# A change to a kernel

A Trainium2 kernel in raw Bass for eight cores. Each change is traced through the code before it is run; then its result is given, and at the end why.

## The inputs

From the reference program:

~~~python
kernel_name = 'mk_sandwich_d1_jaxref_1024_d296aa'
def setup_inputs(seed: int = 0):
    np.random.seed(seed)
    _w = jnp.asarray
    def _L0_attn_setup():
        import jax, jax.numpy as jnp
        import numpy as np
        D = 1024
        H = 16
        S = 2048
        B = 2
        LN_EPS = 1e-05
        key = jax.random.key(seed)
        ks = jax.random.split(key, 8)
        x = jax.random.normal(ks[0], (B, S, D), dtype=jnp.float32)
        W_w = jax.random.normal(ks[1], (3 * D, D), dtype=jnp.float32) * 0.02
        W_b = jnp.zeros((3 * D,), dtype=jnp.float32)
        proj_w = jax.random.normal(ks[2], (D, D), dtype=jnp.float32) * 0.02
        proj_b = jnp.zeros((D,), dtype=jnp.float32)
        ln_g = jnp.ones((D,), dtype=jnp.float32)
        ln_b = jnp.zeros((D,), dtype=jnp.float32)
        rpb = jax.random.normal(ks[3], (2 * S - 1, H), dtype=jnp.float32)
        return {'x': x, 'W_w': W_w, 'W_b': W_b, 'proj_w': proj_w, 'proj_b': proj_b, 'ln_g': ln_g, 'ln_b': ln_b, 'rpb': rpb}
    _L0_attn_in = _L0_attn_setup()
    def _L0_ffn_setup():
        import jax, jax.numpy as jnp
        import numpy as np
        HIDDEN = 1024
        INNER = 4096
        def _weight_quant(w):
            scale = 1.0 / jnp.clip(jnp.mean(jnp.abs(w)), 1e-05)
            wq = jnp.clip(jnp.round(w * scale), -1.0, 1.0) / scale
            return w + jax.lax.stop_gradient(wq - w)
        def _act_quant(x):
            scale = 127.0 / jnp.clip(jnp.max(jnp.abs(x), axis=-1, keepdims=True), 1e-05)
            xq = jnp.clip(jnp.round(x * scale), -128.0, 127.0) / scale
            return x + jax.lax.stop_gradient(xq - x)
        def _bitlinear(x, w):
            return jnp.einsum('bsi,oi->bso', _act_quant(x), _weight_quant(w))
        key = jax.random.key(seed)
        k0, k1, k2, k3 = jax.random.split(key, 4)
        x = jax.random.normal(k0, (4, 2048, HIDDEN), dtype=jnp.float32)
        w_gate = jax.random.normal(k1, (INNER, HIDDEN), dtype=jnp.float32) / np.sqrt(HIDDEN)
        w_up = jax.random.normal(k2, (INNER, HIDDEN), dtype=jnp.float32) / np.sqrt(HIDDEN)
        w_down = jax.random.normal(k3, (HIDDEN, INNER), dtype=jnp.float32) / np.sqrt(INNER)
        return {'x': x, 'w_gate': w_gate, 'w_up': w_up, 'w_down': w_down}
    _L0_ffn_in = _L0_ffn_setup()
    _d = {
        "L0_attn_x": _L0_attn_in["x"],
        "L0_attn_W_w": _L0_attn_in["W_w"],
        "L0_attn_W_b": _L0_attn_in["W_b"],
        "L0_attn_proj_w": _L0_attn_in["proj_w"],
        "L0_attn_proj_b": _L0_attn_in["proj_b"],
        "L0_attn_ln_g": _L0_attn_in["ln_g"],
        "L0_attn_ln_b": _L0_attn_in["ln_b"],
        "L0_attn_rpb": _L0_attn_in["rpb"],
        "L0_ffn_w_gate": _L0_ffn_in["w_gate"],
        "L0_ffn_w_up": _L0_ffn_in["w_up"],
        "L0_ffn_w_down": _L0_ffn_in["w_down"],
    }
    _x0 = _d["L0_attn_x"]
    _d["L0_attn_x"] = jax.random.normal(jax.random.fold_in(jax.random.key(seed), 1), (8, 2048, 1024), dtype=_x0.dtype)
    del _x0
    return _d
~~~

## The kernel

This version passes the check below. Parts that the changes do not touch are left out, as marked.

~~~python
import numpy as np
from contextlib import ExitStack
import concourse.bass as bass
import concourse.mybir as mybir
from concourse.ap import AP
from concourse.bass_utils import run_bass_kernel_spmd
from concourse.alu_op_type import AluOpType
F32 = mybir.dt.float32
BF16 = mybir.dt.bfloat16
F8 = mybir.dt.float8e4
I32 = mybir.dt.int32
AF = mybir.ActivationFunctionType
AX = mybir.AxisListType
OP = AluOpType
D = 1024
H = 16
INNER = 4096
S = 2048
NT = S // 128
NP = H // 2
R = 2 * S - 1
NEG = -1.0e30
GROUPS = [(hp, qd, kt) for hp in range(NP) for qd in range(4) for kt in range(4 * qd + 4)]
NG = len(GROUPS)
PER_PAIR = NG // NP
LAG = 2
def first_of_quarter(gg):
    return GROUPS[gg][2] == 0
def last_of_quarter(gg):
    return GROUPS[gg][2] == 4 * GROUPS[gg][1] + 3
def quarter_of(gg):
    return GROUPS[gg][0] * 4 + GROUPS[gg][1]
def end_of_quarter(q):
    return PER_PAIR * (q // 4) + (4, 12, 24, 40)[q % 4]
def columns(gg):
    _, qd, kt = GROUPS[gg]
    j = max(0, kt - 4 * qd)
# ... lines 38 to 44 stand in the diff
def units_by(gg):
    return U_EARLY + (NU - U_EARLY) * _COLS[gg + 1] // _COLS[NG]
def group_of_unit(u):
    return min(gg for gg in range(NG) if units_by(gg) > u)
def small_uses():
    order, at = [], {}
    for f in range(4):
        order += [("q", 0, f), ("k", 0, f)]
    ready = {m: group_of_unit(32 * (UNITS.index(("sum", m)) + 1) - 1) + 4 for m in range(3)}
    for gg in range(NG):
        if last_of_quarter(gg):
            hp, qd, _ = GROUPS[gg]
            at[gg] = len(order)
# ... lines 58 to 64 stand in the diff
    return order, at
SMALL, SMALL_AT = small_uses()
def small_index(kind, a, b):
    return SMALL.index((kind, a, b))
class Own:
    def __init__(self, sem):
        self.sem = sem
        self.n = 0
    def inc(self, ins):
        self.n += 1
        ins.then_inc(self.sem, 1)
    def wait(self, E):
        E.wait_ge(self.sem, self.n)
def build():
    nc = bass.Bass("TRN2", target_bir_lowering=False)
# ... lines 80 to 86 stand in the diff
    projb_row = din("projb_row", [1, D])
    lng_row = din("lng_row", [1, D])
    lnb_row = din("lnb_row", [1, D])
    rpbmt = din("rpbmt", [H * R])
    wgT = din("wgT", [D, INNER])
# ... lines 92 to 98 stand in the diff
    wu_dram = nc.dram_tensor("wu_q", [D, INNER], F8, kind="Internal").ap()
    wd_dram = nc.dram_tensor("wd_q", [INNER, D], F8, kind="Internal").ap()
    st = ExitStack()
    with st:
        def sem(nm):
            return st.enter_context(nc.semaphore(nm))
# ... lines 105 to 118 stand in the diff
                                                 sem("v_mv2"), sem("p_rs2"))
        v_x1, v_mv3, p_rs3, v_sx, a_xi, v_xq = (sem("v_x1"), sem("v_mv3"), sem("p_rs3"), sem("v_sx"),
                                                sem("a_xi"), sem("v_xq"))
        t_tr, a_tr = sem("t_tr"), sem("a_tr")
        t_gu, a_silu, v_prod, v_sg, a_gi, v_gq = (sem("t_gu"), sem("a_silu"), sem("v_prod"), sem("v_sg"),
                                                  sem("a_gi"), sem("v_gq"))
        v_mvo, p_rso, a_o, p_fin, s_out = sem("v_mvo"), sem("p_rso"), sem("a_o"), sem("p_fin"), sem("s_out")
        place, offset = {}, {}
        def region(start, parts):
            for nm, shape, dt, size in parts:
                n = size * int(np.prod(shape[1:]))
                start = (start + 31) // 32 * 32
                place[nm] = nc.alloc_sbuf_tensor_at(nm, shape, dt, offset=start)
                offset[nm] = start
# ... lines 133 to 139 stand in the diff
            ("wsum", [128, 3], F32, 4), ("mw", [128, 3], F32, 4), ("th", [128, 3], F32, 4), ("nth", [128, 3], F32, 4),
            ("mv1", [128, 2], F32, 4), ("rs1", [128, 1], F32, 4), ("mv2", [128, 2], F32, 4), ("rs2", [128, 1], F32, 4),
# ... lines 142 to 145 left out
        e1 = region(e0, [("oT", [128, NP, S], BF16, 2), ("wproj_bf", [128, 8, D], BF16, 2)])
        e2 = region(e1, [("wg_sb", [128, 8, INNER], F8, 1)])
# ... lines 148 to 157 stand in the diff
                         ("x1b", [128, 3, D], F32, 4), ("xq_tm", [128, D], BF16, 2), ("xq_fm", [128, 2, 8, 128], BF16, 2),
                         ("gu", [128, INNER], F32, 4), ("g_act", [128, 2, 512], BF16, 2), ("gq_tm", [128, 2, D], BF16, 2),
                         ("gq_fm", [128, 32, 128], BF16, 2), ("ob", [128, D], F32, 4),
# ... lines 161 to 164 left out
        (id_bf, j_bf, ones_bf, ones_f, wb_sb, wbq_sb, neghalf, mask_sb) = (place[n] for n in (
            "id_bf", "j_bf", "ones_bf", "ones_f", "wb_sb", "wbq_sb", "neghalf", "mask_sb"))
        (mvx, rsx, nbx, st6, wacc, wsum, mw, th, nth) = (place[n] for n in (
            "mvx", "rsx", "nbx", "st6", "wacc", "wsum", "mw", "th", "nth"))
        (mv1, rs1, mv2, rs2, mv3, rs3, c2, sx, rsg, rsu) = (place[n] for n in (
            "mv1", "rs1", "mv2", "rs2", "mv3", "rs3", "c2", "sx", "rsg", "rsu"))
        (mx, mg, sg, rsd, mvo, rso, bo, to) = (place[n] for n in ("mx", "mg", "sg", "rsd", "mvo", "rso", "bo", "to"))
        (oT, wproj_bf, wg_sb, x_sb, wv_bf, xn_fm, wu_sb, v_sb, k_sb, w2) = (place[n] for n in (
            "oT", "wproj_bf", "wg_sb", "x_sb", "wv_bf", "xn_fm", "wu_sb", "v_sb", "k_sb", "w2"))
        (p_sb, wqk_bf, osb, rec, chunk, c1, stage, xn_bf, bv_bc) = (place[n] for n in (
            "p_sb", "wqk_bf", "osb", "rec", "chunk", "c1", "stage", "xn_bf", "bv_bc"))
# ... lines 176 to 180 left out
        with ExitStack() as m:
            ps_v = [psum(m, f"ps_v{i}", [128, D]) for i in range(2)]
            ps_tr = [psum(m, f"ps_tr{i}", [128, D], BF16) for i in range(2)]
            ps_sm = [psum(m, f"ps_sm{i}", [128, 512]) for i in range(2)]
        with ExitStack() as m:
            ps_s = [psum(m, f"ps_s{i}", [128, 2, 512]) for i in range(2)]
            ps_o = psum(m, "ps_o", [128, 512])
            ps_den = psum(m, "ps_den", [128, 512])
        with ExitStack() as m:
            ps_g = [psum(m, f"ps_g{i}", [128, 512]) for i in range(2)]
            ps_u = [psum(m, f"ps_u{i}", [128, 512]) for i in range(2)]
            ps_dn = psum(m, "ps_dn", [128, D])
            ps_pj = psum(m, "ps_pj", [128, 512])
# ... lines 194 to 199 stand in the diff
            return u - 128
        def row_block(mat, i):
            if mat == 2:
# ... lines 203 to 208 left out
        def sync_program(E):
            for t in range(4):
                E.dma_start(out=x_sb[:, t, :], in_=x_in[t * 128:(t + 1) * 128, :]).then_inc(l_x[t], 16)
            E.dma_start(out=wb_sb[:], in_=wb_pc).then_inc(l_const, 16)
            E.dma_start(out=mask_sb[:], in_=mask_in).then_inc(l_const, 16)
            E.dma_start(out=bv_bc[:], in_=AP(wbv_row.tensor, 0, [[0, 128], [1, D]])).then_inc(l_bv, 16)
# ... lines 215 to 258 stand in the diff
            E.dma_start(out=b_bc[:], in_=AP(lnb_row.tensor, 0, [[0, 128], [1, D]])).then_inc(l_bc, 16)
            def load_down(pi):
# ... lines 261 to 284 left out
            store_out(NT - 1)
            E.wait_ge(s_out, 16 * NT)
# ... lines 287 to 308 stand in the diff
                own.inc(E.tensor_scalar(rsx[:, t:t + 1], mvx[:, t, 1:2], 1e-5, None, OP.add))
                own.wait(E)
                own.inc(E.tensor_tensor(rsx[:, t:t + 1], rsx[:, t:t + 1], neghalf[:], OP.pow))
                own.wait(E)
# ... lines 313 to 330 stand in the diff
                own.wait(E)
                E.tensor_tensor(rs[:], rs[:], neghalf[:], OP.pow).then_inc(done, 1)
            def rstd_out(t):
                E.wait_ge(v_mvo, t + 1)
                own.inc(E.tensor_tensor(to[:], mvo[:, 1:2], rsd[:, t:t + 1], OP.mult))
                own.wait(E)
                own.inc(E.tensor_tensor(to[:], to[:], rsd[:, t:t + 1], OP.mult))
                own.wait(E)
                own.inc(E.tensor_scalar(to[:], to[:], 1e-5, None, OP.add))
                own.wait(E)
                own.inc(E.tensor_tensor(to[:], to[:], neghalf[:], OP.pow))
                own.wait(E)
                own.inc(E.tensor_tensor(rso[:], to[:], rsd[:, t:t + 1], OP.mult))
                own.wait(E)
                own.inc(E.tensor_tensor(to[:], mvo[:, 0:1], rso[:], OP.mult))
                own.wait(E)
                E.tensor_tensor(bo[:], c2[:, t:t + 1], to[:], OP.subtract).then_inc(p_rso, 1)
            def add_residual(t):
                E.wait_ge(a_o, t + 1)
                E.tensor_tensor(ob[:], ob[:], x1b[:, t % 3, :], OP.add).then_inc(p_fin, 1)
            def add_bias(t):
                if t < NT:
                    E.wait_ge(a_xpb, t + 1)
                    E.tensor_tensor(yb[:], yb[:], pb_bc[:], OP.add).then_inc(p_xpb, 1)
            E.wait_ge(l_bc, 48)
            add_bias(0)
            for t in range(-1, NT + 2):
# ... lines 358 to 360 left out
                if t + 1 < NT:
                    rstd(t + 1, mv1, rs1, v_mv1, p_rs1)
                    rstd(t + 1, mv2, rs2, v_mv2, p_rs2)
# ... lines 364 to 370 stand in the diff
                if t >= 2:
                    E.wait_ge(a_xtr, t - 1)
                for c in range(8):
                    mm = E.transpose(ps_tr[t % 2][:, c * 128:(c + 1) * 128], xn_bf[:, t % 2, c * 128:(c + 1) * 128], id_bf[:])
                mm.then_inc(t_xtr, 1)
            def values(t):
                if t == 0:
                    E.wait_ge(l_wv, 16 * 8)
# ... lines 379 to 381 left out
                for kc in range(8):
                    for fh in range(2):
                        mm = E.matmul(ps_v[t % 2][:, fh * 512:(fh + 1) * 512], xn_fm[:, kc, t * 128:(t + 1) * 128],
                                      wv_bf[:, kc, fh * 512:(fh + 1) * 512], start=(kc == 0), stop=(kc == 7))
                mm.then_inc(t_v, 1)
# ... lines 387 to 402 stand in the diff
                transpose_x(t)
                if t >= 4 and t % 4 == 0:
# ... lines 405 to 412 left out
            def scores(gg):
                hp, qd, kt = GROUPS[gg]
                n, j = columns(gg)
                q0 = qd * 512 + j
                b0 = q0 - kt * 128
                if gg < 2:
                    E.wait_ge(v_v, NT)
# ... lines 420 to 434 stand in the diff
                quarter = quarter_of(gg)
                E.wait_ge(a_exp, gg + 1)
                if kt == 0:
                    if quarter == 0:
# ... lines 439 to 453 stand in the diff
                if gg >= LAG:
                    weigh_values(gg - LAG)
                    if last_of_quarter(gg - LAG):
                        for n in SMALL_AT[gg - LAG]:
                            small(n)
            def project(t, fh):
# ... lines 460 to 462 left out
                for hp in range(NP):
                    mm = E.matmul(ps_pj[:], oT[:, hp, t * 128:(t + 1) * 128], wproj_bf[:, hp, fh * 512:(fh + 1) * 512],
                                  start=(hp == 0), stop=(hp == NP - 1))
                mm.then_inc(t_pj, 1)
            def transpose_xq(t):
                E.wait_ge(v_xq, t + 1)
                E.wait_ge(a_tr, place_xq(t))
                for c in range(8):
                    mm = E.transpose(ps_t3[:, c * 128:(c + 1) * 128], xq_tm[:, c * 128:(c + 1) * 128], id_bf[:])
                mm.then_inc(t_tr, 1)
            def transpose_gu(t, j):
                E.wait_ge(v_gq, 4 * t + j + 1)
                E.wait_ge(a_tr, place_gu(t, j))
                for c in range(8):
                    mm = E.transpose(ps_t3[:, c * 128:(c + 1) * 128], gq_tm[:, j % 2, c * 128:(c + 1) * 128], id_bf[:])
                mm.then_inc(t_tr, 1)
            def gate_up(t, k):
# ... lines 480 to 488 left out
                for kc in range(8):
                    mm = E.matmul(ps_u[k % 2][:], xq_fm[:, t % 2, kc, :], wu_sb[:, kc, k * 512:(k + 1) * 512],
                                  start=(kc == 0), stop=(kc == 7))
                mm.then_inc(t_gu, 1)
            def down(t, i):
# ... lines 494 to 498 left out
                for kc in range(4 * i, 4 * i + 4):
                    for fh in range(2):
                        mm = E.matmul(ps_dn[:, fh * 512:(fh + 1) * 512], gq_fm[:, kc, :],
                                      wd_sb[:, pi % 4, kc - 4 * i, fh * 512:(fh + 1) * 512],
# ... lines 503 to 510 stand in the diff
            E.wait_ge(l_wu, 32)
# ... lines 512 to 518 stand in the diff
                        gate_up(t, k)
# ... lines 520 to 528 left out
        def vector_program(E):
            own = Own(v_own)
            E.memset(ones_f[:], 1.0)
            E.memset(ones_bf[:], 1.0).then_inc(v_set, 1)
            def stats_x(t):
# ... lines 534 to 536 left out
                own.wait(E)
                E.bn_aggr(mvx[:, t, :], st6[:, t % 2, :]).then_inc(v_mvx, 1)
            def norm_x(t):
# ... lines 540 to 542 left out
                E.tensor_scalar(xn_bf[:, t % 2, :], x_sb[:, t % 4, :], mvx[:, t, 0:1], rsx[:, t:t + 1],
                                OP.subtract, OP.mult).then_inc(v_xn, 1)
            def keep_values(t):
                E.wait_ge(t_v, t + 1)
# ... lines 547 to 596 stand in the diff
                    stats_x(t + 1)
# ... lines 598 to 644 stand in the diff
                if fh == 0:
                    E.wait_ge(p_xpb, t + 1)
                E.tensor_tensor(yb[:, cols], ps_pj[:], yb[:, cols], OP.add).then_inc(v_y, 1)
            def row_stats(of, mv, done):
                E.bn_stats(st6[:, 0, 0:6], of[:, 0:512])
                own.inc(E.bn_stats(st6[:, 0, 6:12], of[:, 512:1024]))
                own.wait(E)
# ... lines 652 to 655 left out
            def norm_y(t):
                E.wait_ge(p_rs1, t + 1)
                own.inc(E.scalar_tensor_tensor(yb[:], yb[:], mv1[:, 0:1], g_bc[:], OP.subtract, OP.mult))
                own.wait(E)
                own.inc(E.scalar_tensor_tensor(yb[:], yb[:], rs1[:], b_bc[:], OP.mult, OP.add))
                own.wait(E)
                row_stats(yb, mv2, v_mv2)
            def residual(t):
# ... lines 664 to 668 left out
                E.scalar_tensor_tensor(x1b[:, t % 3, :], yb[:], rs2[:], xr[:], OP.mult, OP.add).then_inc(v_x1, 1)
                E.wait_ge(v_x1, t + 1)
                row_stats(x1b[:, t % 3, :], mv3, v_mv3)
            def scale_x1(t):
# ... lines 673 to 675 left out
                own.wait(E)
                own.inc(E.reduce_max(s1, yb[:], axis=AX.X, apply_absolute_value=True))
                own.wait(E)
                own.inc(E.tensor_scalar(s1, s1, 1e-5, None, OP.max))
                own.wait(E)
                E.scalar_tensor_tensor(rsg[:, t:t + 1], s1, 1.0 / 127.0, mw[:, 0:1], OP.mult, OP.mult)
                own.inc(E.scalar_tensor_tensor(rsu[:, t:t + 1], s1, 1.0 / 127.0, mw[:, 1:2], OP.mult, OP.mult))
                own.wait(E)
                own.inc(E.reciprocal(s1, s1))
                own.wait(E)
                E.tensor_scalar(s1, s1, 127.0, None, OP.mult).then_inc(v_sx, 1)
# ... lines 687 to 691 left out
            def product(t, k):
# ... lines 693 to 695 left out
                E.tensor_tensor(gu[:, k * 512:(k + 1) * 512], g_act[:, k % 2, :], ps_u[k % 2][:], OP.mult).then_inc(v_prod, 1)
# ... lines 697 to 701 left out
            def scale_gu(t):
                own.wait(E)
                own.inc(E.reduce_max(mg[:, 0:1], mx[:, t % 2, :], axis=AX.X))
                own.wait(E)
                own.inc(E.tensor_scalar(mg[:, 1:2], mg[:, 0:1], rsu[:, t:t + 1], 1e-5, OP.mult, OP.max))
                own.wait(E)
                E.scalar_tensor_tensor(rsd[:, t:t + 1], mg[:, 1:2], 1.0 / 127.0, mw[:, 2:3], OP.mult, OP.mult)
                own.inc(E.reciprocal(mg[:, 0:1], mg[:, 1:2]))
                own.wait(E)
                E.scalar_tensor_tensor(sg[:, t:t + 1], mg[:, 0:1], 127.0, rsu[:, t:t + 1], OP.mult, OP.mult).then_inc(v_sg, 1)
# ... lines 712 to 731 left out
            for t in range(NT + 2):
# ... lines 733 to 769 left out
                if t < NT:
# ... lines 771 to 773 left out
                    round_gu(t, 0)
# ... lines 775 to 802 stand in the diff
                E.wait_ge(l_xr, 16 * (t + 1))
                if t:
                    E.wait_ge(v_xq, t)
                E.activation(yb[:], xr[:], AF.Identity, bias=nbx[:, t:t + 1], scale=rsx[:, t:t + 1]).then_inc(a_xpb, 1)
            def integers_x(t):
                E.wait_ge(v_sx, t + 1)
                E.activation(yb_i[:], yb[:], AF.Identity, scale=sx[:, t:t + 1]).then_inc(a_xi, 1)
# ... lines 810 to 821 left out
            def silu(t, k):
# ... lines 823 to 826 left out
                E.activation(g_act[:, k % 2, :], ps_g[k % 2][:], AF.Silu, scale=rsg[:, t:t + 1]).then_inc(a_silu, 1)
            def integers_gu(t, j):
                if j == 0:
                    E.wait_ge(v_sg, t + 1)
                cols = slice(j * 1024, (j + 1) * 1024)
                E.activation(gu_i[:, cols], gu[:, cols], AF.Identity, scale=sg[:, t:t + 1]).then_inc(a_gi, 1)
            def scale_out(t):
# ... lines 834 to 836 left out
                E.activation(ob[:], ps_dn[:], AF.Identity, bias=bo[:], scale=rso[:]).then_inc(a_o, 1)
# ... lines 838 to 862 left out
        with nc.Block() as block:
            @block.tensor
            def _(E):
                tensor_program(E)
            @block.vector
            def _(E):
                vector_program(E)
            @block.scalar
            def _(E):
                scalar_program(E)
            @block.gpsimd
            def _(E):
                gpsimd_program(E)
            @block.sync
            def _(E):
# ... lines 878 to 880 left out
def _host_inputs(L0_attn_W_w, L0_attn_W_b, L0_attn_proj_w, L0_attn_proj_b,
                 L0_attn_ln_g, L0_attn_ln_b, L0_attn_rpb,
                 L0_ffn_w_gate, L0_ffn_w_up, L0_ffn_w_down):
    f = np.asarray
    Ww = f(L0_attn_W_w, dtype=np.float32)
# ... lines 886 to 892 stand in the diff
        "projb_row": np.ascontiguousarray(f(L0_attn_proj_b, dtype=np.float32).reshape(1, 1024)),
        "lng_row": np.ascontiguousarray(f(L0_attn_ln_g, dtype=np.float32).reshape(1, 1024)),
        "lnb_row": np.ascontiguousarray(f(L0_attn_ln_b, dtype=np.float32).reshape(1, 1024)),
        "rpbmt": np.ascontiguousarray(rpb[::-1, :].T).reshape(-1),
        "wgT": np.ascontiguousarray(f(L0_ffn_w_gate, dtype=np.float32).T),
# ... lines 898 to 906 stand in the diff
           L0_attn_ln_g, L0_attn_ln_b, L0_attn_rpb, L0_ffn_w_gate, L0_ffn_w_up,
           L0_ffn_w_down):
    x = np.asarray(L0_attn_x, dtype=np.float32)
# ... lines 910 to 923 left out
~~~

## The check

Each version is built for the chip and then run in the instruction-level simulator with its race detector on. The run must end, and the outputs must be finite and agree with the reference within bounds. A version can fail by a data race, a semaphore race, a deadlock, NaN or inf, wrong values, a read of memory that it has not written, or a refusal by the build. The simulator fills memory that was never written with NaN and refuses most reads of bytes that still belong to an earlier tile.

## Change 1, to the kernel above

~~~diff
--- before.py
+++ after.py
@@ -38,7 +38,7 @@
     return 512 - 128 * j, 128 * j
 UNITS = [("sum", 0), ("sum", 1), ("sum", 2), ("quant", 0), ("quant", 1), ("quant", 2)]
 NU = 32 * len(UNITS)
-U_EARLY = 8
+U_EARLY = 10
 _COLS = [0]
 for _g in range(NG):
     _COLS.append(_COLS[-1] + columns(_g)[0])
@@ -58,7 +58,7 @@
             if hp + 1 < NP:
                 order += [("q", hp + 1, qd), ("k", hp + 1, qd)]
             for m in range(3):
-                if m in ready and gg >= ready[m]:
+                if m in ready and gg >= ready[m] + 8:
                     order.append(("mean", m, 0))
                     del ready[m]
             at[gg] = range(at[gg], len(order))
@@ -80,7 +80,8 @@
     def din(name, shape):
         return nc.dram_tensor(name, shape, F32, kind="ExternalInput").ap()
     x_in = din("x", [S, D])
-    wqkvT = din("wqkvT", [D, 3 * D])
+    wqk = din("wqk", [NP, 128, 2 * D])
+    wvT = din("wvT", [D, D])
     wb_pc = din("wb_pc", [128, 24])
     wbv_row = din("wbv_row", [1, D])
     wprojT = din("wprojT", [D, D])
@@ -92,7 +93,7 @@
     wuT = din("wuT", [D, INNER])
     wdT = din("wdT", [INNER, D])
     id_in = din("id_in", [128, 128])
-    j_in = din("j_in", [128, 128])
+    j_in = din("j_in", [128, 64])
     mask_in = din("mask_in", [128, 128])
     out = nc.dram_tensor("out", [S, D], F32, kind="ExternalOutput").ap()
     rpb_dram = nc.dram_tensor("rpb_bf", [H * R], BF16, kind="Internal").ap()
@@ -105,14 +106,15 @@
         def sems(nm, n):
             return [sem(nm + str(i)) for i in range(n)]
         v_own, a_own, p_own = sem("v_own"), sem("a_own"), sem("p_own")
-        l_const, l_constp, v_set, l_bv, l_rpb = sem("l_const"), sem("l_constp"), sem("v_set"), sem("l_bv"), sem("l_rpb")
+        l_const, l_id, l_j, v_set, l_bv, l_rpb = (sem("l_const"), sem("l_id"), sem("l_j"), sem("v_set"), sem("l_bv"),
+                                                  sem("l_rpb"))
         l_x, v_mvx, p_rsx, v_xn = sems("l_x", 4), sem("v_mvx"), sem("p_rsx"), sem("v_xn")
         t_xtr, a_xtr, l_wv, t_v, v_v = sem("t_xtr"), sem("a_xtr"), sem("l_wv"), sem("t_v"), sem("v_v")
-        l_wqk, t_sm, v_sm = sem("l_wqk"), sem("t_sm"), sem("v_sm")
-        l_w2, v_w2 = sems("l_w2", 2), sem("v_w2")
-        t_s, a_exp, t_pv, a_ln, a_rec, v_osb, v_o = (sem("t_s"), sem("a_exp"), sem("t_pv"), sem("a_ln"),
-                                                     sem("a_rec"), sem("v_osb"), sem("v_o"))
-        l_ch, v_wu, v_wsum, s_st = sems("l_ch", 3), sem("v_wu"), sem("v_wsum"), sems("s_st", 4)
+        l_wqk, t_sm, a_sm, v_mean = sems("l_wqk", 2), sem("t_sm"), sem("a_sm"), sem("v_mean")
+        l_w2, p_w2 = sems("l_w2", 2), sem("p_w2")
+        t_s, a_exp, t_pv, a_ln, a_rec, a_osb, p_o = (sem("t_s"), sem("a_exp"), sem("t_pv"), sem("a_ln"),
+                                                     sem("a_rec"), sem("a_osb"), sem("p_o"))
+        l_ch, v_wu, v_wsum, v_c1, s_st = sems("l_ch", 4), sem("v_wu"), sem("v_wsum"), sem("v_c1"), sems("s_st", 2)
         l_wp, l_wu, l_wd, t_wd = sem("l_wp"), sem("l_wu"), sems("l_wd", 4), sem("t_wd")
         l_bc, l_xr, a_xpb, p_xpb = sem("l_bc"), sem("l_xr"), sem("a_xpb"), sem("p_xpb")
         t_pj, v_y, v_mv1, p_rs1, v_mv2, p_rs2 = (sem("t_pj"), sem("v_y"), sem("v_mv1"), sem("p_rs1"),
@@ -133,7 +135,7 @@
                 start += n
             return start
         e0 = region(16512, [
-            ("id_bf", [128, 128], BF16, 2), ("j_bf", [128, 128], BF16, 2), ("ones_bf", [128, 64], BF16, 2),
+            ("id_bf", [128, 128], BF16, 2), ("j_bf", [128, 64], BF16, 2), ("ones_bf", [128, 64], BF16, 2),
             ("ones_f", [128, 128], F32, 4), ("wb_sb", [128, 24], F32, 4), ("wbq_sb", [128, 8], F32, 4),
             ("neghalf", [128, 1], F32, 4), ("mvx", [128, NT, 2], F32, 4), ("rsx", [128, NT], F32, 4),
             ("nbx", [128, NT], F32, 4), ("st6", [128, 2, 12], F32, 4), ("wacc", [128, 3, 32], F32, 4),
@@ -148,10 +150,10 @@
         region(e1, [("x_sb", [128, 4, D], F32, 4), ("wv_bf", [128, 8, D], BF16, 2)])
         e3 = region(e2, [("xn_fm", [128, 8, S], BF16, 2)])
         region(e2, [("wu_sb", [128, 8, INNER], F8, 1)])
-        e4 = region(e3, [("v_sb", [128, NT, D], BF16, 2), ("k_sb", [128, 2, S], BF16, 2), ("w2", [128, 2, 2, S], BF16, 2)])
-        e5 = region(e4, [("p_sb", [128, 4, 2, 512], BF16, 2), ("wqk_bf", [128, 2, 8, 128], BF16, 2),
-                         ("osb", [128, 512], F32, 4), ("rec", [128, 512], F32, 4), ("chunk", [128, 3, D], F32, 4),
-                         ("c1", [128, D], BF16, 2), ("stage", [128, 4, D], F8, 1)])
+        e4 = region(e3, [("v_sb", [128, NT, D], BF16, 2), ("k_sb", [128, 2, S], BF16, 2), ("w2", [128, 2, S + 64], BF16, 2)])
+        e5 = region(e4, [("p_sb", [128, 3, 2, 512], BF16, 2), ("osb", [128, 512], F32, 4),
+                         ("rec", [128, 512], F32, 4), ("wqk_bf", [128, 2, 2, 8, 128], BF16, 2), ("chunk", [128, 4, D], F32, 4),
+                         ("c1", [128, 2, D], BF16, 2), ("stage", [128, 2, D], F8, 1)])
         region(e4, [("xn_bf", [128, 2, D], BF16, 2), ("bv_bc", [128, D], F32, 4)])
         e6 = region(e5, [("mask_sb", [128, 128], F32, 4)])
         e7 = region(e3, [("wd_sb", [128, 4, 4, D], F8, 1), ("xr", [128, D], F32, 4), ("yb", [128, D], F32, 4),
@@ -194,6 +196,11 @@
             ps_t3 = psum(m, "ps_t3", [128, D], BF16)
         NSMALL = len(SMALL)
         LAST_QK = max(n for n in range(NSMALL) if SMALL[n][0] != "mean")
+        def small_taken(E, n):
+            if SMALL[n][0] == "mean":
+                E.wait_ge(v_mean, sum(1 for i in range(n + 1) if SMALL[i][0] == "mean"))
+            else:
+                E.wait_ge(a_sm, sum(1 for i in range(n + 1) if SMALL[i][0] != "mean"))
         def unit(u):
             return UNITS[u // 32] + (u % 32,)
         def staged(u):
@@ -215,44 +222,44 @@
             def load_block(u):
                 _, mat, i = unit(u)
                 at, step = row_block(mat, i)
-                if u >= 3:
-                    E.wait_ge(v_wu, u - 2)
-                E.dma_start(out=chunk[:, u % 3, :], in_=AP((wgT, wuT, wdT)[mat].tensor, at, [[step, 128], [1, 1024]])
-                            ).then_inc(l_ch[u % 3], 16)
+                if u >= 4:
+                    E.wait_ge(v_wu, u - 3)
+                E.dma_start(out=chunk[:, u % 4, :], in_=AP((wgT, wuT, wdT)[mat].tensor, at, [[step, 128], [1, 1024]])
+                            ).then_inc(l_ch[u % 4], 16)
             for t in range(4, NT):
                 E.wait_ge(v_xn, t - 3)
                 E.dma_start(out=x_sb[:, t % 4, :], in_=x_in[t * 128:(t + 1) * 128, :]).then_inc(l_x[t % 4], 16)
-                if 6 <= t <= 8:
-                    load_block(t - 6)
+                if 4 <= t <= 7:
+                    load_block(t - 4)
             def store_block(u):
                 _, mat, i = unit(u)
                 at, step = row_block(mat, i)
                 k = staged(u)
                 E.wait_ge(v_wu, u + 1)
                 E.dma_start(out=AP((None, wu_dram, wd_dram)[mat].tensor, at, [[step, 128], [1, 1024]]),
-                            in_=stage[:, k % 4, :]).then_inc(s_st[k % 4], 16)
+                            in_=stage[:, k % 2, :]).then_inc(s_st[k % 2], 16)
             def load_up():
                 E.wait_ge(t_sm, LAST_QK + 1)
-                for i in range(4):
-                    E.wait_ge(s_st[i], 16 * 8)
+                for i in range(2):
+                    E.wait_ge(s_st[i], 16 * 16)
                 for i in range(2):
                     E.dma_start(out=wu_sb[:, 4 * i:4 * i + 4, :],
                                 in_=AP(wu_dram.tensor, i * 512 * INNER, [[INNER, 128], [128 * INNER, 4], [1, INNER]])
                                 ).then_inc(l_wu, 16)
             up_at = max(160, min(u for u in range(NU) if u >= U_EARLY and group_of_unit(u) >= PER_PAIR * (NP - 1) + LAG))
             for u in range(NU):
-                if u >= 3:
+                if u >= 4:
                     load_block(u)
-                if u - 3 >= 128:
-                    store_block(u - 3)
+                if u - 4 >= 128:
+                    store_block(u - 4)
                 if u == up_at:
                     load_up()
-            for u in range(NU - 3, NU):
+            for u in range(NU - 4, NU):
                 store_block(u)
             E.wait_ge(t_pv, NG)
-            E.wait_ge(v_o, 4 * NP)
-            for i in range(4):
-                E.wait_ge(s_st[i], 16 * 16)
+            E.wait_ge(p_o, 4 * NP)
+            for i in range(2):
+                E.wait_ge(s_st[i], 16 * 32)
             E.dma_start(out=xr[:], in_=x_in[0:128, :]).then_inc(l_xr, 16)
             E.dma_start(out=pb_bc[:], in_=AP(projb_row.tensor, 0, [[0, 128], [1, D]])).then_inc(l_bc, 16)
             E.dma_start(out=g_bc[:], in_=AP(lng_row.tensor, 0, [[0, 128], [1, D]])).then_inc(l_bc, 16)
@@ -287,22 +294,25 @@
         def gpsimd_program(E):
             own = Own(p_own)
             def load_qk(hp):
-                for s in range(2):
-                    E.dma_start(out=wqk_bf[:, s, :, :],
-                                in_=AP(wqkvT.tensor, s * D + hp * 128, [[3 * D, 128], [128 * 3 * D, 8], [1, 128]])
-                                ).then_inc(l_wqk, 16)
+                E.dma_start(out=wqk_bf[:, hp % 2, :, :, :].rearrange("p a b c -> p (a b c)"), in_=wqk[hp, :, :]
+                            ).then_inc(l_wqk[hp % 2], 16)
             def load_bias(hp):
                 for s in range(2):
-                    E.dma_start(out=w2[:, hp % 2, s, :],
-                                in_=AP(rpb_dram.tensor, (2 * hp + s) * R + S - 128, [[1, 128], [1, S]])
+                    E.dma_start(out=w2[64 * s:64 * s + 64, hp % 2, :],
+                                in_=AP(rpb_dram.tensor, (2 * hp + s) * R + S - 128, [[1, 64], [1, S + 64]])
                                 ).then_inc(l_w2[hp % 2], 16)
-            E.dma_start(out=id_bf[:], in_=id_in).then_inc(l_constp, 16)
+            def mask_bias(hp):
+                E.wait_ge(l_w2[hp % 2], 32 * (hp // 2 + 1))
+                if hp == 0:
+                    E.wait_ge(l_const, 32)
+                E.tensor_tensor(w2[:, hp % 2, 0:128], w2[:, hp % 2, 0:128], mask_sb[:], OP.add).then_inc(p_w2, 1)
+            E.dma_start(out=id_bf[:], in_=id_in).then_inc(l_id, 16)
             load_qk(0)
             for kc in range(8):
-                E.dma_start(out=wv_bf[:, kc, :], in_=AP(wqkvT.tensor, kc * 128 * 3 * D + 2 * D, [[3 * D, 128], [1, D]])
-                            ).then_inc(l_wv, 16)
-            E.dma_start(out=j_bf[:], in_=j_in).then_inc(l_constp, 16)
+                E.dma_start(out=wv_bf[:, kc, :], in_=wvT[kc * 128:(kc + 1) * 128, :]).then_inc(l_wv, 16)
+            E.dma_start(out=j_bf[:], in_=j_in).then_inc(l_j, 16)
             E.dma_start(out=rpb_dram, in_=rpbmt).then_inc(l_rpb, 16)
+            load_qk(1)
             E.memset(neghalf[:], -0.5)
             for t in range(NT):
                 E.wait_ge(v_mvx, t + 1)
@@ -313,18 +323,30 @@
                 own.inc(E.tensor_scalar(nbx[:, t:t + 1], mvx[:, t, 0:1], -1.0, None, OP.mult))
                 own.wait(E)
                 E.tensor_tensor(nbx[:, t:t + 1], nbx[:, t:t + 1], rsx[:, t:t + 1], OP.mult).then_inc(p_rsx, 1)
+            def normalize(quarter):
+                hp, qd = divmod(quarter, 4)
+                E.wait_ge(a_osb, quarter + 1)
+                E.wait_ge(a_rec, quarter + 1)
+                E.tensor_tensor(oT[:, hp, qd * 512:(qd + 1) * 512], osb[:], rec[:], OP.mult).then_inc(p_o, 1)
             E.wait_ge(l_rpb, 16)
             load_bias(0)
             load_bias(1)
-            for hp in range(1, NP):
-                E.wait_ge(t_sm, small_index("k", hp - 1, 3) + 1)
-                load_qk(hp)
-                if hp + 1 < NP:
-                    E.wait_ge(t_s, PER_PAIR * hp)
-                    load_bias(hp + 1)
-                if hp == 1:
-                    E.dma_start(out=wproj_bf[:], in_=AP(wprojT.tensor, 0, [[D, 128], [128 * D, 8], [1, D]])
-                                ).then_inc(l_wp, 16)
+            mask_bias(0)
+            mask_bias(1)
+            E.wait_ge(t_sm, small_index("k", 0, 3) + 1)
+            load_qk(2)
+            E.dma_start(out=wproj_bf[:], in_=AP(wprojT.tensor, 0, [[D, 128], [128 * D, 8], [1, D]])).then_inc(l_wp, 16)
+            for hp in range(NP):
+                for qd in range(4):
+                    normalize(4 * hp + qd)
+                    if qd == 1 and hp >= 1 and hp + 1 < NP:
+                        mask_bias(hp + 1)
+                if hp + 2 < NP:
+                    E.wait_ge(t_s, PER_PAIR * (hp + 1))
+                    load_bias(hp + 2)
+                if hp + 3 < NP:
+                    E.wait_ge(t_sm, small_index("k", hp + 1, 3) + 1)
+                    load_qk(hp + 3)
             def rstd(n, mv, rs, got, done):
                 E.wait_ge(got, n + 1)
                 own.inc(E.tensor_scalar(rs[:], mv[:, 1:2], 1e-5, None, OP.add))
@@ -364,7 +386,7 @@
                     rstd(t + 1, mv3, rs3, v_mv3, p_rs3)
                     add_bias(t + 2)
         def tensor_program(E):
-            E.wait_ge(l_constp, 32)
+            E.wait_ge(l_id, 16)
             E.wait_ge(v_set, 1)
             def transpose_x(t):
                 E.wait_ge(v_xn, t + 1)
@@ -387,16 +409,16 @@
             def small(n):
                 kind, a, f = SMALL[n]
                 if n >= 2:
-                    E.wait_ge(v_sm, n - 1)
+                    small_taken(E, n - 2)
                 if kind == "mean":
                     E.wait_ge(v_wsum, a + 1)
                     E.matmul(ps_sm[n % 2][:, 0:1], ones_f[:], wsum[:, a:a + 1], start=True, stop=True).then_inc(t_sm, 1)
                     return
                 if a == 0:
                     E.wait_ge(a_xtr, 4 * f + 4)
-                E.wait_ge(l_wqk, 32 * (a + 1))
+                E.wait_ge(l_wqk[a % 2], 16 * (a // 2 + 1))
                 for kc in range(8):
-                    mm = E.matmul(ps_sm[n % 2][:], wqk_bf[:, "qk".index(kind), kc, :],
+                    mm = E.matmul(ps_sm[n % 2][:], wqk_bf[:, a % 2, "qk".index(kind), kc, :],
                                   xn_fm[:, kc, f * 512:(f + 1) * 512], start=(kc == 0), stop=(kc == 7))
                 mm.then_inc(t_sm, 1)
             for t in range(NT):
@@ -420,15 +442,21 @@
                 else:
                     E.wait_ge(a_exp, gg - 1)
                 if first_of_quarter(gg):
-                    E.wait_ge(v_sm, small_index("k", hp, qd) + 1)
+                    small_taken(E, small_index("k", hp, qd))
                     if qd == 0:
-                        E.wait_ge(v_w2, hp + 1)
-                for s in range(2):
-                    E.matmul(ps_s[gg % 2][:, s, 0:n], k_sb[64 * s:64 * s + 64, hp % 2, kt * 128:(kt + 1) * 128],
-                             oT[64 * s:64 * s + 64, hp, q0:q0 + n], start=True, stop=False)
-                for s in range(2):
-                    mm = E.matmul(ps_s[gg % 2][:, s, 0:n], j_bf[:], w2[:, hp % 2, s, b0:b0 + n], start=False, stop=True)
-                mm.then_inc(t_s, 1)
+                        E.wait_ge(p_w2, hp + 1)
+                def dots(s, start):
+                    return E.matmul(ps_s[gg % 2][:, s, 0:n], k_sb[64 * s:64 * s + 64, hp % 2, kt * 128:(kt + 1) * 128],
+                                    oT[64 * s:64 * s + 64, hp, q0:q0 + n], start=start, stop=not start)
+                def bias(s, start):
+                    for c in range(2):
+                        E.matmul(ps_s[gg % 2][64 * c:64 * c + 64, s, 0:n], j_bf[64 * s:64 * s + 64, :],
+                                 w2[64 * s:64 * s + 64, hp % 2, b0 + 64 - 64 * c:b0 + 64 - 64 * c + n],
+                                 start=start, stop=not start)
+                dots(0, True)
+                bias(1, True)
+                bias(0, False)
+                dots(1, False).then_inc(t_s, 1)
             def weigh_values(gg):
                 hp, qd, kt = GROUPS[gg]
                 n, j = columns(gg)
@@ -439,15 +467,16 @@
                         E.wait_ge(a_xtr, NT)
                     else:
                         E.wait_ge(a_ln, quarter)
-                        E.wait_ge(v_osb, quarter)
+                        E.wait_ge(a_osb, quarter)
                 first, last = kt == 0, kt == 4 * qd + 3
                 for s in range(2):
                     E.matmul(ps_o[64 * s:64 * s + 64, j:512], v_sb[:, kt, hp * 128 + 64 * s:hp * 128 + 64 * s + 64],
-                             p_sb[:, gg % 4, s, 0:n], start=first, stop=last)
+                             p_sb[:, gg % 3, s, 0:n], start=first, stop=last)
                 for s in range(2):
-                    mm = E.matmul(ps_den[64 * s:64 * s + 64, j:512], ones_bf[:], p_sb[:, gg % 4, s, 0:n],
+                    mm = E.matmul(ps_den[64 * s:64 * s + 64, j:512], ones_bf[:], p_sb[:, gg % 3, s, 0:n],
                                   start=first, stop=last)
                 mm.then_inc(t_pv, 1)
+            E.wait_ge(l_j, 16)
             for gg in range(NG + LAG):
                 if gg < NG:
                     scores(gg)
@@ -503,8 +532,9 @@
                                       start=(kc == 0), stop=(kc == 31))
                 mm.then_inc(t_wd, 1)
             E.wait_ge(l_wp, 16)
-            E.wait_ge(v_o, 4 * NP)
-            E.wait_ge(v_sm, NSMALL)
+            E.wait_ge(p_o, 4 * NP)
+            for n in range(NSMALL - 2, NSMALL):
+                small_taken(E, n)
             project(0, 0)
             project(0, 1)
             transpose_xq(0)
@@ -512,7 +542,7 @@
             E.wait_ge(v_wu, NU)
             E.wait_ge(a_exp, NG)
             E.wait_ge(a_ln, 4 * NP)
-            E.wait_ge(v_osb, 4 * NP)
+            E.wait_ge(a_osb, 4 * NP)
             for t in range(NT + 1):
                 for k in range(8):
                     if t < NT:
@@ -547,50 +577,54 @@
                 if t == 0:
                     E.wait_ge(l_bv, 16)
                 E.tensor_tensor(v_sb[:, t, :], ps_v[t % 2][:], bv_bc[:], OP.add).then_inc(v_v, 1)
-            def keep_small(n):
-                kind, a, f = SMALL[n]
+            def mean_of(mat):
+                n = small_index("mean", mat, 0)
                 E.wait_ge(t_sm, n + 1)
-                if kind == "mean":
-                    own.inc(E.tensor_scalar(mw[:, a:a + 1], ps_sm[n % 2][:, 0:1], 1.0 / float(D * INNER), 1e-5,
-                                            OP.mult, OP.max))
-                    own.wait(E)
-                    E.tensor_scalar(th[:, a:a + 1], mw[:, a:a + 1], 0.5, None, OP.mult)
-                    own.inc(E.tensor_scalar(nth[:, a:a + 1], mw[:, a:a + 1], -0.5, None, OP.mult))
-                    own.wait(E)
-                    E.wait_ge(v_sm, n)
-                    E.tensor_scalar(mg[:, 0:1], mw[:, a:a + 1], 1.0, None, OP.mult).then_inc(v_sm, 1)
-                    return
-                cols = slice(f * 512, (f + 1) * 512)
-                if kind == "q":
-                    E.tensor_scalar(oT[:, a, cols], ps_sm[n % 2][:], 1.0 / 32.0, wbq_sb[:, a:a + 1],
-                                    OP.mult, OP.add).then_inc(v_sm, 1)
-                else:
-                    if a >= 2:
-                        E.wait_ge(t_s, PER_PAIR * (a - 1))
-                    E.tensor_scalar(k_sb[:, a % 2, cols], ps_sm[n % 2][:], wb_sb[:, 8 + a:9 + a], None, OP.add
-                                    ).then_inc(v_sm, 1)
-            def weight_unit(u):
-                kind, mat, i = unit(u)
-                E.wait_ge(l_ch[u % 3], 16 * (u // 3 + 1))
-                if kind == "sum":
-                    E.tensor_reduce(wacc[:, mat, i:i + 1], chunk[:, u % 3, :], AX.X, OP.add,
-                                    apply_absolute_value=True).then_inc(v_wu, 1)
-                    if i == 31:
-                        E.wait_ge(v_wu, u + 1)
-                        E.tensor_reduce(wsum[:, mat:mat + 1], wacc[:, mat, :], AX.X, OP.add).then_inc(v_wsum, 1)
-                    return
-                own.inc(E.tensor_scalar(c1[:], chunk[:, u % 3, :], nth[:, mat:mat + 1], None, OP.is_lt))
-                own.wait(E)
+                own.inc(E.tensor_scalar(mw[:, mat:mat + 1], ps_sm[n % 2][:, 0:1], 1.0 / float(D * INNER), 1e-5,
+                                        OP.mult, OP.max))
+                own.wait(E)
+                E.tensor_scalar(th[:, mat:mat + 1], mw[:, mat:mat + 1], 0.5, None, OP.mult)
+                E.tensor_scalar(nth[:, mat:mat + 1], mw[:, mat:mat + 1], -0.5, None, OP.mult).then_inc(v_mean, 1)
+                E.wait_ge(v_mean, mat + 1)
+            def sum_block(u):
+                _, mat, i = unit(u)
+                E.wait_ge(l_ch[u % 4], 16 * (u // 4 + 1))
+                E.tensor_reduce(wacc[:, mat, i:i + 1], chunk[:, u % 4, :], AX.X, OP.add,
+                                apply_absolute_value=True).then_inc(v_wu, 1)
+                if i == 31:
+                    E.wait_ge(v_wu, u + 1)
+                    E.tensor_reduce(wsum[:, mat:mat + 1], wacc[:, mat, :], AX.X, OP.add).then_inc(v_wsum, 1)
+            def below(u):
+                _, mat, i = unit(u)
+                k = u - 96
+                if i == 0:
+                    mean_of(mat)
+                E.wait_ge(l_ch[u % 4], 16 * (u // 4 + 1))
+                if k >= 2:
+                    E.wait_ge(v_wu, u - 1)
+                E.tensor_scalar(c1[:, k % 2, :], chunk[:, u % 4, :], nth[:, mat:mat + 1], None, OP.is_lt).then_inc(v_c1, 1)
+            def ternary(u):
+                _, mat, i = unit(u)
+                k = u - 96
+                E.wait_ge(v_c1, k + 1)
                 if mat == 0:
                     dst = wg_sb[:, i // 4, (i % 4) * 1024:(i % 4) * 1024 + 1024]
                 else:
-                    k = staged(u)
-                    dst = stage[:, k % 4, :]
-                    if k >= 4:
-                        E.wait_ge(s_st[k % 4], 16 * (k // 4))
-                E.scalar_tensor_tensor(dst, chunk[:, u % 3, :], th[:, mat:mat + 1], c1[:], OP.is_gt, OP.subtract,
+                    j = staged(u)
+                    dst = stage[:, j % 2, :]
+                    if j >= 2:
+                        E.wait_ge(s_st[j % 2], 16 * (j // 2))
+                E.scalar_tensor_tensor(dst, chunk[:, u % 4, :], th[:, mat:mat + 1], c1[:, k % 2, :], OP.is_gt, OP.subtract,
                                        saturate=False).then_inc(v_wu, 1)
-                E.wait_ge(v_wu, u + 1)
+            def weight_unit(u):
+                if u < 96:
+                    sum_block(u)
+                    return
+                below(u)
+                if u > 96:
+                    ternary(u - 1)
+                if u == NU - 1:
+                    ternary(u)
             stats_x(0)
             for t in range(NT):
                 if t + 1 < NT:
@@ -598,47 +632,15 @@
                 norm_x(t)
                 if t == 0:
                     E.wait_ge(l_const, 32)
-                    E.tensor_scalar(wbq_sb[:], wb_sb[:, 0:8], 1.0 / 32.0, None, OP.mult)
-                if t >= 5 and t % 4 == 1:
-                    keep_small(2 * (t // 4 - 1))
-                    keep_small(2 * (t // 4 - 1) + 1)
+                    E.tensor_scalar(wbq_sb[:], wb_sb[:, 0:8], 1.0 / 32.0, None, OP.mult).then_inc(v_set, 1)
                 if t >= 5:
                     keep_values(t - 5)
                 if t >= NT - U_EARLY:
                     weight_unit(t - (NT - U_EARLY))
-            keep_small(6)
-            keep_small(7)
             for t in range(NT - 5, NT):
                 keep_values(t)
-            def bias_rows(hp):
-                E.wait_ge(l_w2[hp % 2], 32 * (hp // 2 + 1))
-                E.tensor_tensor(w2[:, hp % 2, 0, 0:128], w2[:, hp % 2, 0, 0:128], mask_sb[:], OP.add)
-                E.tensor_tensor(w2[:, hp % 2, 1, 0:128], w2[:, hp % 2, 1, 0:128], mask_sb[:], OP.add).then_inc(v_w2, 1)
-            def take_output(quarter):
-                E.wait_ge(t_pv, end_of_quarter(quarter))
-                if quarter:
-                    E.wait_ge(v_o, quarter)
-                E.tensor_copy(osb[:], ps_o[:]).then_inc(v_osb, 1)
-            def normalize(quarter):
-                hp, qd = divmod(quarter, 4)
-                E.wait_ge(v_osb, quarter + 1)
-                E.wait_ge(a_rec, quarter + 1)
-                E.tensor_tensor(oT[:, hp, qd * 512:(qd + 1) * 512], osb[:], rec[:], OP.mult).then_inc(v_o, 1)
-            bias_rows(0)
-            units_done = U_EARLY
-            for gg in range(NG + LAG):
-                if gg >= LAG and last_of_quarter(gg - LAG):
-                    quarter = quarter_of(gg - LAG)
-                    take_output(quarter)
-                    for n in SMALL_AT[gg - LAG]:
-                        keep_small(n)
-                    normalize(quarter)
-                    if quarter % 4 == 1 and quarter // 4 + 1 < NP:
-                        bias_rows(quarter // 4 + 1)
-                if gg < NG:
-                    for u in range(units_done, units_by(gg)):
-                        weight_unit(u)
-                    units_done = max(units_done, units_by(gg))
+            for u in range(U_EARLY, NU):
+                weight_unit(u)
             def add_proj(t, fh):
                 cols = slice(fh * 512, (fh + 1) * 512)
                 E.wait_ge(t_pj, 2 * t + fh + 1)
@@ -775,28 +777,50 @@
                     round_gu(t, 1)
         def scalar_program(E):
             own = Own(a_own)
+            def keep_small(n):
+                kind, a, f = SMALL[n]
+                E.wait_ge(t_sm, n + 1)
+                cols = slice(f * 512, (f + 1) * 512)
+                if kind == "q":
+                    E.activation(oT[:, a, cols], ps_sm[n % 2][:], AF.Identity, bias=wbq_sb[:, a:a + 1], scale=1.0 / 32.0
+                                 ).then_inc(a_sm, 1)
+                elif kind == "k":
+                    if a >= 2:
+                        E.wait_ge(t_s, PER_PAIR * (a - 1))
+                    E.activation(k_sb[:, a % 2, cols], ps_sm[n % 2][:], AF.Identity, bias=wb_sb[:, 8 + a:9 + a], scale=1.0
+                                 ).then_inc(a_sm, 1)
             for t in range(NT):
                 E.wait_ge(t_xtr, t + 1)
                 E.activation(xn_fm[:, :, t * 128:(t + 1) * 128], ps_tr[t % 2][:].rearrange("p (a b) -> p a b", a=8),
                              AF.Identity, scale=1.0).then_inc(a_xtr, 1)
+                if t == 3:
+                    E.wait_ge(v_set, 2)
+                if t >= 4 and t % 4 == 0:
+                    keep_small(2 * (t // 4 - 1))
+                    keep_small(2 * (t // 4 - 1) + 1)
+            keep_small(6)
+            keep_small(7)
             def exp_scores(gg):
                 n, _ = columns(gg)
                 E.wait_ge(t_s, gg + 1)
-                if gg >= 4:
-                    E.wait_ge(t_pv, gg - 3)
-                E.activation(p_sb[:, gg % 4, :, 0:n], ps_s[gg % 2][:, :, 0:n], AF.Exp, scale=1.0).then_inc(a_exp, 1)
-            def reciprocal_sums(quarter):
+                if gg >= 3:
+                    E.wait_ge(t_pv, gg - 2)
+                E.activation(p_sb[:, gg % 3, :, 0:n], ps_s[gg % 2][:, :, 0:n], AF.Exp, scale=1.0).then_inc(a_exp, 1)
+            def take_output(quarter):
                 E.wait_ge(t_pv, end_of_quarter(quarter))
                 if quarter:
-                    E.wait_ge(v_o, quarter)
+                    E.wait_ge(p_o, quarter)
                 E.activation(rec[:], ps_den[:], AF.Ln, scale=1.0).then_inc(a_ln, 1)
+                E.activation(osb[:], ps_o[:], AF.Identity, scale=1.0).then_inc(a_osb, 1)
                 E.wait_ge(a_ln, quarter + 1)
                 E.activation(rec[:], rec[:], AF.Exp, scale=-1.0).then_inc(a_rec, 1)
             for gg in range(NG + LAG):
                 if gg < NG:
                     exp_scores(gg)
                 if gg >= LAG and last_of_quarter(gg - LAG):
-                    reciprocal_sums(quarter_of(gg - LAG))
+                    take_output(quarter_of(gg - LAG))
+                    for n in SMALL_AT[gg - LAG]:
+                        keep_small(n)
             def norm_of_x(t):
                 if t >= NT:
                     return
@@ -886,7 +910,8 @@
     Wb = f(L0_attn_W_b, dtype=np.float32)
     rpb = f(L0_attn_rpb, dtype=np.float32)
     shared = {
-        "wqkvT": np.ascontiguousarray(Ww.T),
+        "wqk": np.ascontiguousarray(Ww[0:2048].reshape(2, 8, 128, 8, 128).transpose(1, 4, 0, 3, 2)).reshape(8, 128, 2048),
+        "wvT": np.ascontiguousarray(Ww[2048:3072].T),
         "wb_pc": np.ascontiguousarray(Wb.reshape(24, 128).T),
         "wbv_row": np.ascontiguousarray(Wb[2048:3072].reshape(1, 1024)),
         "wprojT": np.ascontiguousarray(f(L0_attn_proj_w, dtype=np.float32).T),
@@ -898,9 +923,9 @@
         "wuT": np.ascontiguousarray(f(L0_ffn_w_up, dtype=np.float32).T),
         "wdT": np.ascontiguousarray(f(L0_ffn_w_down, dtype=np.float32).T),
         "id_in": np.eye(128, dtype=np.float32),
-        "j_in": np.eye(128, dtype=np.float32)[::-1].copy(),
+        "j_in": np.concatenate([np.eye(64, dtype=np.float32)[::-1]] * 2, axis=0).copy(),
     }
-    m = np.arange(128)[:, None] + np.arange(128)[None, :]
+    m = np.arange(128)[:, None] % 64 + np.arange(128)[None, :]
     shared["mask_in"] = np.where(m <= 126, np.float32(NEG), np.float32(0.0))
     return shared
 def kernel(L0_attn_x, L0_attn_W_w, L0_attn_W_b, L0_attn_proj_w, L0_attn_proj_b,
~~~

### Trace

1. The diff, hunk by hunk.
   - Constants: `U_EARLY` 8 → 10; the "mean" entries of `SMALL` move 8 groups later.
   - Inputs: `wqkvT` is split into `wqk` and `wvT`; `j_in` becomes [128,64].
   - Semaphores: `l_id`/`l_j` replace `l_constp`; `a_sm`, `v_mean`, `p_w2`, `a_osb`, `p_o`, `v_c1` are new; `l_wqk` has 2; `l_ch` 3 → 4; `s_st` 4 → 2.
   - SBUF: `w2` [128,2,S+64], `p_sb` 3 slots, `wqk_bf` doubled, `chunk` 4, `c1` 2, `stage` 2.
   - `small_taken` picks `v_mean` or `a_sm`.
   - Sync: chunk loads are 4 deep, with early loads at t = 4..7; stores trail by 4.
   - Pool: takes `mask_bias` and `normalize`, and loads pairs further ahead.
   - PE: `scores` becomes `dots`/`bias` on 64-row halves; `p_sb` goes modulo 3.
   - Vector: loses small copies, output copy and normalize; weight rounding becomes `below`/`ternary`.
   - Scalar: gains `keep_small` and the `osb` copy.
   - Host: new layouts for `wqk`, `j_in` and the mask.

2. SBUF space and aliases. `w2` shrinks from 16384 to 8448 bytes. The e4 group goes from 34816 to 6144+2048+2048+8192+16384+4096+2048 = 40960. The net change is -1792, and `j_bf` saves 128 more, so space does not grow. Does the early `load_qk(1)` hit live bytes? `xn_bf` and `bv_bc` cover e4..e4+8192, while `wqk_bf` starts at e4+10240 and `chunk` at e4+18432. `p_sb` and `osb` do overlap them, but the first scores carry `E.wait_ge(v_v, NT)`, and both are written after scores. Disjoint or ordered.

3. Bias values. `w2[64s+p, c]` holds rpb index S-128+p+c; the largest is S-128+63+S+63 = 2S-2 = R-1, in bounds. The half c gives output row 64c+m the column b0+64-64c+n at p = 63-m, hence index S-1-(64c+m)+b0+n, the old S-1-k+b0+n. The mask `p%64 + col <= 126` becomes n <= 64c+m-1, so it is still causal. The last column read is 1536+64+512-1 = 2111 = S+63. The values agree.

4. PSUM in `scores`. Bank s=0 receives `dots(0, True)` then `bias(0, False)`, both from rows 0-63. Bank s=1 receives `bias(1, True)` on partition halves 0-63 and 64-127, then `dots(1, False)`, all from rows 64-127. The Trainium skill's PSUM page says `first_mm` clears only the written quadrants of its bank, and that different row tiles may not share a bank at once. Each bank here sees one row tile, and the two halves clear different quadrants. No lost sum here.

5. Pool ordering. `load_bias(2)` follows `t_s >= 40`, so pair 0's scores are done; `mask_bias(2)` waits `l_w2[0] >= 64`, and pair 2's scores wait `p_w2 >= 3`. Pair 1's mask is applied up front. `load_qk(3)` waits for k(1,3), the last user of slot 1. `normalize(q)` needs `a_osb` and `a_rec`, and `take_output(q+1)` needs `p_o >= q+1`. No cycle in this chain.

6. Scalar and the small slots. `exp_scores(gg)` waits `t_pv >= gg-2`, which frees slot gg%3. PE's first `weigh_values` of a quarter waits `a_ln` and `a_osb`. `wbq_sb` and `wb_sb` are covered by `v_set >= 2`, which Vector raises after `l_const >= 32`. A mean's slot stays held until Vector reaches u = 96, 128 or 160; up to u = 160 those units need chunks, stores and earlier means, none of them waiting on the small that follows the mean.

7. `below`/`ternary` in steady state. At u = 131, `below(131)` waits `v_wu >= 130`, which frees c1 slot 1. `ternary(130)` has j = 2 and waits `s_st[0] >= 16`. `store_block(128)` stands at sync u = 132 behind `load_block(132)`, which waits `v_wu >= 129`; Vector has given 130. Reads of `c1` wait `v_c1`. `up_at` comes to 170, where stores through 166 are issued, so the 16*16 on each of two stage semaphores is attainable.

8. The start-up of chunk loading remains. Sync's loop is:
   `for t in range(4, NT): E.wait_ge(v_xn, t - 3)` … `if 4 <= t <= 7: load_block(t - 4)`.
   It issues u = 0..3 only. `load_block(4)` comes from the later `for u in range(NU)` under `if u >= 4`, after all twelve x loads, t = 4..15. The last of these, t = 15, waits `v_xn >= 12`.

9. Vector's side: `if t >= NT - U_EARLY: weight_unit(t - (NT - U_EARLY))` with NT - U_EARLY = 6.
   - t = 6: unit 0. Sync issued its load at t = 4 with `v_xn >= 1`; available.
   - t = 7, 8, 9: units 1, 2, 3, loaded at sync t = 5, 6, 7, needing `v_xn` 2, 3, 4; available.
   - t = 10: `norm_x(10)` raises `v_xn` to 11, then `weight_unit(4)` calls `sum_block(4)`, which waits `E.wait_ge(l_ch[4 % 4], 16 * (4 // 4 + 1))`, that is `l_ch[0] >= 32`.

10. Can `l_ch[0]` reach 32? Its first 16 came from block 0; the second comes only from `load_block(4)`. Sync passes t = 14 (`v_xn >= 11`) and stops at t = 15 for `v_xn >= 12`. The twelfth increment is on `norm_x(11)`, issued in Vector's trip t = 11, after the stuck wait in Vector's own stream. `norm_x` is the only printed incrementer of `v_xn`. Vector waits for sync and sync waits for Vector.

11. Check against the earlier constants. With `U_EARLY` 8, unit 0 fell at t = 8 and unit 3, the first one loaded after the loop, at t = 11, after `norm_x(11)` had made `v_xn` 12. That version had exactly no slack. The change moves the start two trips earlier and adds only one prefetched block, so the first late unit now lands at t = 10 instead of 11. An increment of `v_xn` is missing by one.

12. Weighing. The score layout, PSUM use, new handshakes and space hold in the printed lines. The wait cycle depends on program order within two instruction streams and on fixed counts, so no timing escapes it, and it is met during the x phase before any attention score. The forecast is a deadlock: Vector at `l_ch[0] >= 32` in trip 10, sync at `v_xn >= 12`, and the other engines behind them.

Verdict before the run: it deadlocks (chance of passing: 3 in 100).

### Result

The version deadlocked.

~~~text
DeadlockException: Deadlock detected!
simulate(): machine quiescent with 5 timeline(s) still parked — deadlock:
  Core 0: DVE waits for SP, SP waits for DVE.
  Core 0: DVE is stuck at I-9987 (EventSemaphore, just before kernel.py:592): l_ch0 (Sem136) is 16 and must be >= 32. SP I-15352 (DMACopy, kernel.py:227) would add 16, but comes 3 instructions after I-15349, where SP is stuck; 46 more instructions would add to it.
  Core 0: SP is stuck at I-15349 (EventSemaphore, just before kernel.py:231): v_xn (Sem115) is 11 and must be >= 12. DVE I-9996 (TensorScalarPtr, kernel.py:573) would add 1, but comes 9 instructions after I-9987, where DVE is stuck; 4 more instructions would add to it.
  Core 0: ACT is stuck at I-12413 (EventSemaphore, just before kernel.py:794): t_xtr (Sem116) is 11 and must be >= 12. PE I-402 (Matmult, kernel.py:396) would add 1, but comes 9 instructions after I-393, where PE is stuck; 4 more instructions would add to it.
  Core 0: PE is stuck at I-393 (EventSemaphore, just before kernel.py:396): v_xn (Sem115) is 11 and must be >= 12. DVE I-9996 (TensorScalarPtr, kernel.py:573) would add 1, but comes 9 instructions after I-9987, where DVE is stuck; 4 more instructions would add to it.
  Core 0: PL is stuck at I-14652 (EventSemaphore, just before kernel.py:319): v_mvx (Sem113) is 12 and must be >= 13. DVE I-9993 (BNStatsAggregate, kernel.py:568) would add 1, but comes 6 instructions after I-9987, where DVE is stuck; 3 more instructions would add to it.
~~~

## Trying a fix

Steps 8 to 11 found this fault: the message has DVE at `l_ch0` 16 of 32, SP at `v_xn` 11 of 12. A repair must issue block 4 by `v_xn >= 11`. Adding it at sync's t = 14 keeps `U_EARLY` at 10 and every x load in order.

~~~diff
--- before.py
+++ after.py
@@ -232,4 +232,6 @@
                 if 4 <= t <= 7:
                     load_block(t - 4)
+                if t == 14:
+                    load_block(4)
             def store_block(u):
                 _, mat, i = unit(u)
@@ -249,5 +251,5 @@
             up_at = max(160, min(u for u in range(NU) if u >= U_EARLY and group_of_unit(u) >= PER_PAIR * (NP - 1) + LAG))
             for u in range(NU):
-                if u >= 4:
+                if u >= 5:
                     load_block(u)
                 if u - 4 >= 128:
~~~

Block 4 now follows `v_xn >= 11` and `v_wu >= 1`, both raised before Vector needs it in trip 10. Unit 5 falls at trip 11, after `norm_x(11)` has released t = 15, so `load_block(5)` can issue. Slot counts stay the same because block 4 is only moved. The remaining risk is a fault in the attention phase that the early stop hid; its recounted handshakes hold. Chance of passing: 84 in 100.

The patched version passed the check.

The run confirms that the reported cycle is gone and that nothing it hid fails the check; the patched version was not run on a chip. Issuing block 4 at t = 14 cures the fault and keeps `U_EARLY` at 10. The try's "A repair must issue block 4 by `v_xn >= 11`" is too strong: with `U_EARLY` 9, unit 4 would fall at t = 11, after `norm_x(11)`. The two hunks were not tested singly.

## Why change 1 failed

Each engine issues its waits in program order, as the code shows, so a load behind a wait cannot serve a consumer that raises the awaited count later in its own stream. With `U_EARLY` 8, unit 3 came after `norm_x(11)`, which protected these lines. A chip would hang too, since the Trainium skill's page on hangs lists unsatisfiable semaphore waits as a cause; not run there.

The trace in hindsight. The forecast was right. Steps 8 to 10 decided it, and step 11's comparison with `U_EARLY` 8 also recounts. One line of step 1 is wrong, with no effect on the verdict: `+ 8` moves the threshold `ready[m]`, but the "mean" entries are appended only under `if last_of_quarter(gg)`, so they do not each move 8 groups. The byte sums of step 2 (34816, 40960, net -1792) and `up_at` = 170 in step 7 hold. Step 10 rests on printed incrementers of `v_xn` only; the message names a `TensorScalarPtr` on DVE as the next and counts 4 more, which fits `norm_x` in trips 11 to 15. The failing run stopped in the x phase, so of steps 3 to 7 it reaches only step 6's `v_set` wait and the first small slots (ACT stands in its trip t = 11, past `keep_small` at t = 4 and t = 8); the patched version keeps those lines and passes.

To carry over. When a change starts a consumer's units earlier inside a loop, recount for each early unit where the producer issues its load, and whether any wait at or before that point in the producer's stream needs an increment that the consumer gives only later in its own stream. Here the stuck wait was not in `load_block(4)` but at t = 15, ahead of it.
